# A change to a kernel

A Trainium2 kernel in Tile. Each change is traced through the code before it is run; then its result is given, and at the end why.

## The inputs

From the reference program:

~~~python
kernel_name = 'mk_hybrid_d1_jaxref_r8_64bb93'
~~~

The reference program's inputs, by name, type and shape:

~~~text
L0_attn_a_x: float32 [8, 512, 128]
L0_attn_a_Wq: float32 [128, 128]
L0_attn_a_Wk: float32 [128, 128]
L0_attn_a_Wv: float32 [128, 128]
L0_attn_a_Wb: float32 [16, 128]
L0_attn_a_Wo: float32 [128, 128]
L0_attn_a_conv_q: float32 [128, 4]
L0_attn_a_conv_k: float32 [128, 4]
L0_attn_a_conv_v: float32 [128, 4]
L0_attn_a_o_norm_w: float32 [8]
L0_attn_b_Wq: float32 [128, 128]
L0_attn_b_Wk: float32 [128, 128]
L0_attn_b_Wv: float32 [128, 128]
L0_attn_b_Wo: float32 [128, 128]
L0_attn_b_bo: float32 [128]
L0_ffn_Wg: float32 [128, 8]
L0_ffn_W1: float32 [8, 128, 256]
L0_ffn_W2: float32 [8, 256, 128]
~~~

## The kernel

This version passes the check below. Parts that the changes do not touch are left out, as marked.

~~~python
import math
import re
from contextlib import ExitStack
import concourse.bass as bass
import concourse.tile as tile
from concourse import mybir
from concourse.masks import make_identity
from concourse._compat import with_exitstack
F32 = mybir.dt.float32
BF16 = mybir.dt.bfloat16
I32 = mybir.dt.int32
AF = mybir.ActivationFunctionType
ALU = mybir.AluOpType
AX = mybir.AxisListType
PSUM = bass.MemoryType.PSUM
DRAM = bass.MemoryType.DRAM
P = 128
NH = 16
HD = 8
NB = 8
CH = 64
HB = 4
NE = 8
NF = 256
NBK = 15
V1 = HD + 1
TK = 4
SUB = 4
LANES = 4
LEAD = 4
WTS = 4
GENERAL = 5
SETS = 3
AHEAD = 8
BUSY = 0.7
SUMS_ON_POOL = ()
PREPARED_ON_POOL = ()
VALUES_ON_POOL = ()
ADDED_ON_PE = ()
AHEAD_OF = 0.0
PLANS = 4
FAVOURED = {}
DENSE = ('g6', 'f7', 'g7')
BIG = float(1 << 30)
LN_EPS = 1e-5
ATT_A_EPS = 1e-6
ATT_B_EPS = 1e-5
TABLES = ("exp", "silu", "sqrt")
TABLE_OF = {AF.Exp: "exp", AF.Tanh: "exp", AF.Silu: "silu", AF.Sqrt: "sqrt"}
class Event:
    at = None
    causes = ()
class Stream:
    def __init__(self, state, key, part, steps):
        self.state, self.key, self.part, self.steps = state, key, part, steps
        self.on = None
        self.done = self.spawned = 0
class Weaver:
    def __init__(self, chains, favoured):
        self.chains, self.favoured = chains, favoured
        self.clock = {}
        self.table = None
        self.stream = Stream(None, (), None, None)
        self.now, self.on, self.lag = 0.0, None, 0.0
        self.since, self.causes = 0.0, []
        self.live = []
        self.steps = []
        self.waiting = None
    def took(self, engine, us, lag=0.1, table=None, lands=0.0):
        start = max(self.clock.get(engine, 0.0), self.now if engine == self.on else self.seen())
        if table and table != self.table:
            self.table = table
            start += 1.3
        self.clock[engine] = start + us
        self.steps.append((engine, us, table, self.waited(engine), (self.stream.key, self.stream.done)))
        self.stream.done += 1
        self.now, self.on, self.lag = start + us + lands, engine, lag
        self.since, self.causes = self.now, [(len(self.steps) - 1, lands, lag, engine)]
    def waited(self, engine=None):
        moved = self.now - self.since
        return [(i, us + moved + (0.0 if on == engine else lag)) for i, us, lag, on in self.causes]
    def seen(self):
        return self.now + self.lag
    def goes_on(self, at):
        if at > self.seen():
            self.now, self.on, self.lag = at, None, 0.0
    def joins(self, at, causes):
# ... lines 88 to 94 left out
        for i, us, lag, on in self.causes + [(i, us, 0.0, None) for i, us in causes]:
# ... lines 96 to 98 left out
        self.since = self.now
    def state(self):
        return self.now, self.on, self.lag, self.since, self.causes
    def spawn(self, steps, part=None):
        ended = Event()
        def run():
            yield from steps
            ended.at, ended.causes = self.seen(), self.waited()
        of = self.stream
        self.live.append(Stream(self.state(), (of.key, of.spawned), part or of.part, run()))
        of.spawned += 1
        return ended
    def run(self):
        def start(s):
            at, was_on, lag = s.state[:3]
            if isinstance(s.on, Event):
                return max(at + lag, s.on.at)
            engine = "ACT" if s.on in TABLES else s.on
            at = max(at + (lag if was_on != engine else 0.0), self.clock.get(engine, 0.0))
            return at + (1.3 if s.on in TABLES and s.on != self.table else 0.0)
        def order(s):
            behind = self.chains.get((s.key, s.done), 0.0) + self.favoured.get(s.part, 0)
            return -behind, starts[s]
        while self.live:
# ... lines 123 to 126 left out
            one = min((s for s in able if starts[s] <= soon), key=order)
            if one.on == "PE" and self.waiting:
                self.waiting(starts[one] - self.clock.get("PE", 0.0))
            self.stream = one
# ... lines 131 to 140 left out
    def behind(self):
        length = [step[1] for step in self.steps]
        for n in range(len(length) - 1, -1, -1):
            for i, us in self.steps[n][3]:
                length[i] = max(length[i], self.steps[i][1] + us + length[n])
        return {step[4]: us for step, us in zip(self.steps, length)}
class Slots:
    def __init__(self, weaver, pool, shape, key, n, held=None):
        self.weaver, self.pool, self.shape, self.key, self.held = weaver, pool, shape, key, held
        self.free = [(0.0, i) for i in range(n)]
        self.freed = Event()
        self.causes = {i: () for i in range(n)}
        self.taken = {}
    def take(self, name):
        while not self.free:
            yield self.freed
        at, i = min(self.free)
        self.free.remove((at, i))
        self.weaver.joins(at, self.causes[i])
        if self.held:
            t = self.held[i]
        else:
            t = self.pool.tile(self.shape, F32, tag=f"{self.key}{i}", name=f"{self.key}_{name}")
        self.taken[id(t)] = t, i
        return t
    def give(self, t):
        _, i = self.taken.pop(id(t))
        self.free.append((self.weaver.seen(), i))
        self.causes[i] = self.freed.causes = self.weaver.waited()
        self.freed.at = self.weaver.seen()
        self.freed = Event()
class Shape:
    def __init__(self, shape):
        self.shape = tuple(shape)
    def __getitem__(self, index):
        index = index if isinstance(index, tuple) else (index,)
        kept = [
            len(range(*i.indices(n))) if isinstance(i, slice) else 1
            for i, n in zip(index, self.shape) if not isinstance(i, int)
        ]
        return Shape(kept + list(self.shape[len(index) :]))
    def rearrange(self, pattern, **sizes):
        old, new = (
            [part.strip("()").split() for part in re.findall(r"\(.*?\)|\w+", side)]
            for side in pattern.split("->")
        )
        for parts, n in zip(old, self.shape):
            known = math.prod(sizes[p] for p in parts if p in sizes)
            sizes.update({p: n // known for p in parts if p not in sizes})
        return Shape(math.prod(sizes[p] for p in parts) for parts in new)
    def unsqueeze(self, at):
        return Shape(self.shape[:at] + (1,) + self.shape[at:])
    def to_broadcast(self, shape):
        return Shape(shape)
class Quiet:
    def tile(self, shape, *args, **kw):
        return Shape(shape)
    def value_load(self, *args, **kw):
        return 0
    def __getattr__(self, name):
        return self
    def __call__(self, *args, **kw):
        return self
    def __enter__(self):
        return self
    def __exit__(self, *args):
        pass
class Timed:
    def __init__(self, weaver, engine, key):
        self.weaver, self.engine, self.key = weaver, engine, key
    def __getattr__(self, op):
        call = getattr(self.engine, op)
        def issue(*args, **kw):
            r = call(*args, **kw)
            self.weaver.took(*duration(self.key, op, args, kw))
            return r
        return issue
def free_size(ap):
    n = 1
    for d in ap.shape[1:]:
        n *= d
    return n
# ... lines 223 to 250 left out
def kernel_body(ctx: ExitStack, tc: tile.TileContext, *tensors: bass.AP):
    chains = {}
    for i in range(PLANS):
        weaver = Weaver(chains, {})
        with ExitStack() as nothing:
            merged(nothing, Quiet(), weaver, *(Shape(t.shape) for t in tensors))
        chains = {
            step: us if i == 0 else (us + chains.get(step, us)) / 2
            for step, us in weaver.behind().items()
        }
    merged(ctx, tc, Weaver(chains, FAVOURED), *tensors)
# ... lines 262 to 277 left out
):
    nc = tc.nc
    B, T, D = x.shape
    NCH = T // CH
    ND = NH * HD
    const = ctx.enter_context(tc.tile_pool(name="const", bufs=1))
    dram = ctx.enter_context(tc.tile_pool(name="dram", bufs=2, space=DRAM))
    xp = ctx.enter_context(tc.tile_pool(name="xp", bufs=LEAD + 2))
    work = ctx.enter_context(tc.tile_pool(name="work", bufs=1))
    small = ctx.enter_context(tc.tile_pool(name="small", bufs=1))
    pair = ctx.enter_context(tc.tile_pool(name="pair", bufs=2))
    slots = ctx.enter_context(tc.tile_pool(name="slots", bufs=1))
    ps = ctx.enter_context(tc.tile_pool(name="ps", bufs=1, space=PSUM))
    factors = ps.tile([P, 2, 2, SUB, TK, HD], F32, name="factors")
# ... lines 292 to 297 left out
    ones = const.tile([P, P], BF16, name="ones")
    nc.vector.memset(ones, 1.0)
    wa = const.tile([P, 3 * D + NH], F32, name="wa")
    nc.sync.dma_start(wa, a_wT)
    cw = const.tile([P, 3, 4], F32, name="cw")
    nc.scalar.dma_start(cw, a_conv)
    woa = const.tile([P, D], F32, name="woa")
    nc.scalar.dma_start(woa, a_woT)
    onw = const.tile([P, 1], F32, name="onw")
    nc.scalar.dma_start(onw, a_onorm)
    wg = const.tile([P, NE + 1], F32, name="wg")
    nc.scalar.dma_start(wg[:, 0:NE], f_wg)
    nc.vector.memset(wg[:, NE:], -(float(D) ** -1.5))
    w12 = dram.tile([NE, P, 2 * NF], F32, name="w12", bufs=1)
    wb = const.tile([P, 3 * D], F32, name="wb")
    wob = const.tile([P, D], F32, name="wob")
    bob = const.tile([1, D], F32, name="bob")
    ones1 = const.tile([1, P], F32, name="ones1")
    nc.vector.memset(ones1, 1.0)
    ident = const.tile([P, P], F32, name="ident")
    make_identity(nc, ident)
    centre = const.tile([P, P], F32, name="centre")
    nc.vector.tensor_scalar(centre, ident, 1.0 / D, None, ALU.subtract)
    squares = const.tile([P, D], BF16, name="squares")
    nc.vector.tensor_scalar(woa, woa, onw, None, ALU.mult)
    tri = const.tile([P, P], F32, name="tri")
# ... lines 324 to 328 left out
    hmask = const.tile([P, ND + NH], F32, name="hmask")
# ... lines 330 to 340 left out
    rank = const.tile([P, HB, NE], F32, name="rank")
    for e in range(NE):
        nc.vector.memset(rank[:, :, e : e + 1], float(NE - e))
    earlier = const.tile([P, P], BF16, name="earlier")
    below = const.tile([P, NE + 1, NE], F32, name="below")
    first = const.tile([1, NBK, NE - 1], F32, name="first")
    helds = [const.tile([P, HB + 1, NE], BF16, name=f"held_{i}") for i in range(SETS)]
    rows_by_expert = [
        [dram.tile([NBK * P, D], F32, name=f"{way}_{i}", bufs=1) for way in ("there", "back")]
        for i in range(SETS)
    ]
    def by_row(at):
        return None if isinstance(at, Shape) else bass.IndirectOffsetOnAxis(ap=at, axis=0)
    def blocks(rows):
        return rows.rearrange("(i p) d -> p i d", p=P)
    mhalf = const.tile([P, HB], F32, name="mhalf")
    nc.gpsimd.memset(mhalf, -0.5)
    wc = const.tile([P, 3, 4, D], F32, name="wc")
    late = const.tile([P, NB, 3], F32, name="late")
    nc.gpsimd.memset(late, 0.0)
    sbd = const.tile([P, NB, ND + NH], F32, name="sbd")
    v1s = [const.tile([P, ND + NH], F32, name=f"v1_{i}") for i in range(3)]
    for i in range(3):
        nc.gpsimd.memset(v1s[i][:, ND:], 1.0)
    def held_in(n, shape, key, pool_=slots):
        return Slots(weaver, pool_, shape, key, n)
    banks = held_in(GENERAL, [P, 512], "s", ps)
    long_banks = held_in(7 - GENERAL, [P, 512], "y", ps)
    ys = held_in(4, [P, NB, CH], "y")
    sts = held_in(2, [P, SUB + 1, TK + 1, HD, HD], "st")
    pjs = held_in(2, [P, SUB, TK, HD, V1], "pj")
    pos = held_in(2, [P, 2, SUB, HD, HD], "po")
    mns = held_in(2, [P, 2 * D], "mn")
    phs = held_in(3, [P, 2 * D], "ph")
    vs = Slots(weaver, None, None, "v", 3, v1s)
    kvs = held_in(2, [P, NH, HD, HD], "kv")
    qss = held_in(1, [P, (NH + 2) * HD * HD], "qs")
    qTs = held_in(2, [P, P], "qT")
    nds = held_in(2, [P, ND + NH], "nd")
    dns = held_in(2, [P, NH], "dn")
    xsTs = held_in(3, [P, HB * P], "xsT")
    hTs = held_in(3, [P, HB * P], "hT")
    ybs = held_in(2, [P, HB, D], "yb")
    xns = held_in(LANES + 1, [P, HB, D], "xn")
    ms = [held_in(3, [P, HB, D], f"m{i}") for i in range(SETS)]
    wts = held_in(SETS * WTS, [P, 2 * NF], "wt")
    ahead = [Slots(weaver, None, None, "ahead", AHEAD, list(range(AHEAD))) for _ in range(SETS)]
    sets = Slots(weaver, None, None, "set", SETS, list(range(SETS)))
    def loading_later_weights():
        for w, by in ((wb, b_wT), (wob, b_woT), (bob, b_bo)):
            yield "SP"
            sp.dma_start(w, by)
        fire("wb")
        zero = yield from ms[0].take("zero")
        yield "POOL"
        pool.memset(zero, 0.0)
        yield "POOL"
        pool.memset(earlier, 1.0)
        nc.gpsimd.affine_select(
            out=earlier, in_=earlier, compare_op=ALU.is_gt, fill=0.0, base=0, pattern=[[1, P]],
            channel_multiplier=-1,
        )
        nc.gpsimd.memset(below, 0.0)
        for e in range(1, NE + 1):
            nc.gpsimd.memset(below[:, e, 0:e], 1.0)
        for i in range(NBK):
            nc.gpsimd.memset(first[:, i, :], float(P * i))
        for held in helds:
            nc.gpsimd.memset(held[:, HB, :], 0.0)
        for half in range(2):
            es = slice(half * NE // 2, (half + 1) * NE // 2)
            for to, by in [(slice(0, NF), f_w1[es])] + [
                (slice(NF + f * D, NF + (f + 1) * D), f_w2[es, f * P : (f + 1) * P, :])
                for f in range(2)
            ]:
                yield "SP"
                sp.dma_start(w12[es, :, to], by)
                weaver.took("SP", 1.5)
        for xd, _ in rows_by_expert:
            for g in range(0, NBK, 4):
                n = min(4, NBK - g)
                yield "SP"
                sp.dma_start(blocks(xd)[:, g : g + n, :], zero[:, 0:n, :])
                weaver.now -= 2.6
        weaver.now += 2.6
        ms[0].give(zero)
# ... lines 427 to 445 left out
    def centred(w, n, name):
        pt = yield from banks.take(f"cw_{name}")
        yield "PE"
        pe.matmul(pt[:, 0:n], centre, w, start=True, stop=True)
        yield "ACT"
        act.copy(w, pt[:, 0:n])
        banks.give(pt)
    xts = {}
    done = {}
    def fired(*key):
        return done.setdefault(key, Event())
    def fire(*key):
        fired(*key).at, fired(*key).causes = weaver.seen(), weaver.waited()
    def all_of(events):
        for e in events:
            yield e
    def layer_norm(xt, name, tag):
        st = small.tile([P, HB, 6], F32, tag="st" + tag, name=f"st_{name}")
        mv = small.tile([P, HB, 2], F32, tag="mv" + tag, name=f"mv_{name}")
# ... lines 465 to 468 left out
        rs = small.tile([P, 2, HB], F32, tag="rs" + tag, name=f"rs_{name}")
# ... lines 470 to 475 left out
        xn = work.tile([P, HB, D], F32, tag="xn" + tag, name=f"xn_{name}")
# ... lines 477 to 483 left out
    def inverse_deviation(xt, mean, name, tag):
        ss = small.tile([P, HB], F32, tag="ss" + tag, name=f"ss_{name}")
# ... lines 486 to 491 left out
        rs = small.tile([P, HB], F32, tag="rs" + tag, name=f"rs_{name}")
# ... lines 493 to 497 left out
    def transposed(src, dst, name, n=HB):
        pt = yield from banks.take(f"pt_{name}")
        yield "PE"
        for j in range(n):
            pe.transpose(pt[:, j * P : (j + 1) * P], src[:, j, :], ident)
        yield "ACT"
        act.copy(dst[:, 0 : n * P], pt[:, 0 : n * P])
        banks.give(pt)
    def in_units(dram, c, i):
        return dram[:, c * CH : (c + 1) * CH, :].rearrange("(j i) t d -> i t j d", i=2)[i]
    NS = CH // TK
    ready = {}
    resident = []
    def prepare(c):
        n = f"a{c}"
        scr = dram.tile([3, NB, NH * HD, CH], F32, tag="scr", name=f"scr_{c}")
        scb = dram.tile([NB, NH, CH], F32, tag="scb", name=f"scb_{c}")
        xt = xp.tile([P, HB, D], F32, tag="x", name=f"x_{n}")
# ... lines 516 to 520 left out
        xnT = work.tile([P, NB, CH + 3], F32, tag="xnTa", name=f"xnT_{n}")
# ... lines 522 to 525 left out
        yield "ACT"
        act.copy(xnT[:, :, 0:3], late)
        act.copy(xnT[:, :, 3:], pt.rearrange("p (b t) -> p b t", b=NB))
        banks.give(pt)
        if c + 1 < NCH:
            yield "ACT"
            act.copy(late, xnT[:, :, CH:])
        if c >= 2:
            yield fired("delta", c - 2)
        qk = pair.tile([P, 2, HD, CH], F32, tag="qk", name=f"qk_{c}", bufs=1)
        vv = pair.tile([P, HD, CH], F32, tag="vv", name=f"vv_{c}", bufs=1)
        be = pair.tile([P, CH], F32, tag="be", name=f"be_{c}", bufs=1)
        kq = pair.tile([P, 2, CH, HD], F32, tag="kq", name=f"kq_{c}")
        sq = [pair.tile([P, CH, HD], F32, tag=f"t8{s}", name=f"sq_{c}_{s}", bufs=1) for s in range(2)]
        nrm = pair.tile([P, 2, CH], F32, tag="nrm", name=f"nrm_{c}")
        def beta():
            pb = yield from banks.take(f"pb_{n}")
            bt = yield from ys.take(f"bt_{n}")
            yield "PE"
            pe.matmul(pb[:NH, :], wa[:, 3 * D :], xnT[:, :, 3:], start=True, stop=True)
            yield "exp"
            act.activation(
                bt[:NH], pb[:NH, :].rearrange("p (b t) -> p b t", b=NB), AF.Tanh, scale=0.5
            )
            banks.give(pb)
            yield "SP"
            sp.dma_start(scb.rearrange("b h t -> h b t"), bt[:NH])
            ys.give(bt)
            yield "SP"
            sp.dma_start(be, scb.rearrange("b h t -> (b h) t"))
        def convolved(s):
            yield tapped[0]
            pp = yield from banks.take(f"pp_{n}_{s}")
            for k in range(4):
                yield "PE"
                pe.matmul(
                    pp, wc[:, s, k, :], xnT[:, :, k : k + CH], start=(k == 0), stop=(k == 3)
                )
            y = yield from ys.take(f"{n}_{s}")
            yield "silu"
            act.activation(y, pp.rearrange("p (b t) -> p b t", b=NB), AF.Silu)
            banks.give(pp)
            yield "SP"
            sp.dma_start(scr[s].rearrange("b c t -> c b t"), y)
            ys.give(y)
            yield "SP"
            sp.dma_start(
                qk[:, s] if s < 2 else vv, scr[s].rearrange("b (h d) t -> (b h) d t", d=HD)
            )
            if s < 2:
                yield "ACT"
                act.activation(sq[s].rearrange("p t d -> p d t"), qk[:, s], AF.Square)
                weaver.took("ACT", 0.55)
                yield "ACT"
                act.copy(kq[:, s].rearrange("p t d -> p d t"), qk[:, s])
                weaver.took("ACT", 0.55)
        landed = [spawn(convolved(1)), spawn(convolved(2)), spawn(beta()), spawn(convolved(0))]
        qn, kn = kq[:, 0], kq[:, 1]
        def norms(s):
            yield landed[0 if s else 3]
            yield "DVE"
            dve.tensor_reduce(nrm[:, s], sq[s], AX.X, ALU.add)
            yield "DVE"
            dve.tensor_scalar(nrm[:, s], nrm[:, s], ATT_A_EPS * ATT_A_EPS, None, ALU.max)
        of_queries = spawn(norms(0))
        yield from norms(1)
        rk = pair.tile([P, CH], F32, tag="rk", name=f"rk_{c}", bufs=1)
        yield "sqrt"
        act.activation(rk, nrm[:, 1], AF.Sqrt, scale=4.0)
        yield "DVE"
        dve.reciprocal(rk, rk)
        br = pair.tile([P, CH], F32, tag="br", name=f"br_{c}", bufs=1)
        yield landed[2]
        yield "DVE"
        dve.scalar_tensor_tensor(br, be, 1.0, rk, ALU.add, ALU.mult)
        dve.scalar_tensor_tensor(rk, br, -2.0, rk, ALU.mult, ALU.mult)
        yield "DVE"
        W = pair.tile([P, CH, 2 * HD], F32, tag="W", name=f"W_{c}")
        dve.tensor_tensor(W[:, :, 0:HD], kn, rk.unsqueeze(2).to_broadcast([P, CH, HD]), ALU.mult)
        yield landed[1]
        yield "POOL" if c in VALUES_ON_POOL else "DVE"
        (pool if c in VALUES_ON_POOL else dve).tensor_tensor(
            W[:, :, HD:].rearrange("p t m -> p m t"), vv,
            br.unsqueeze(1).to_broadcast([P, HD, CH]), ALU.mult,
        )
        steps = "p (s i) d -> p s i d"
        W4, k4, q4 = (t.rearrange(steps, i=TK) for t in (W, kn, qn))
        W2, k2 = (t.rearrange(steps, i=2) for t in (W, kn))
        NP = CH // 2
        spare = pair.tile([P, CH, HD], F32, tag="t81", name=f"spare_{c}", bufs=1)
        w01 = spare.rearrange("p t d -> p (t d)").rearrange("p (s d) -> p s d", s=NP)
        pr = spare[:, 0:NP]
        kk = pair.tile([P, CH], F32, tag="kk", name=f"kk_{c}", bufs=1)
        yield "DVE"
        dve.tensor_tensor(pr, W2[:, :, 1, 0:HD], k2[:, :, 0, :], ALU.mult)
        yield "DVE"
        dve.tensor_reduce(kk[:, 0:NP], pr, AX.X, ALU.add)
        yield "DVE"
        dve.tensor_tensor(
            w01, W2[:, :, 0, :], kk[:, 0:NP].unsqueeze(2).to_broadcast([P, NP, 2 * HD]), ALU.mult
        )
        yield "DVE"
        dve.tensor_tensor(W2[:, :, 1, :], W2[:, :, 1, :], w01, ALU.add)
        pr = spare.rearrange("p (s i j) d -> p s i j d", i=2, j=2)
        for i in range(2):
            yield "DVE"
            dve.tensor_tensor(
                pr[:, :, i], k4[:, :, 0:2, :],
                W4[:, :, 2 + i, 0:HD].unsqueeze(2).to_broadcast([P, NS, 2, HD]), ALU.mult,
            )
        kk2 = kk.rearrange("p (s i j) -> p s i j", i=2, j=2)
        yield "DVE"
        dve.tensor_reduce(kk2, pr, AX.X, ALU.add)
        taken = spare.rearrange("p (s i w) d -> p s i (w d)", i=2, w=2)
        for j in range(2):
            yield "POOL" if c in PREPARED_ON_POOL else "DVE"
            (pool if c in PREPARED_ON_POOL else dve).tensor_tensor(
                taken, W4[:, :, j, :].unsqueeze(2).to_broadcast([P, NS, 2, 2 * HD]),
                kk2[:, :, :, j].unsqueeze(3).to_broadcast([P, NS, 2, 2 * HD]), ALU.mult,
            )
            yield "DVE"
            dve.tensor_tensor(W4[:, :, 2:4, :], W4[:, :, 2:4, :], taken, ALU.add)
        qks = pair.tile([P, TK, NS], F32, tag="qk0", name=f"qk0_{c}")
        def of_q():
            yield of_queries
            pq = pair.tile([P, CH, HD], F32, tag="t80", name=f"pq_{c}", bufs=1)
            pq = pq.rearrange("p (i s) d -> p i s d", i=TK)
            for to, i, j in ((0, 0, 0), (1, 1, 1), (2, 1, 0), (3, 2, 3)):
                yield "POOL"
                pool.tensor_tensor(pq[:, to], q4[:, :, i, :], k4[:, :, j, :], ALU.mult)
            yield "DVE"
            dve.tensor_reduce(qks, pq, AX.X, ALU.add)
        products = spawn(of_q())
        ready[c] = W4, k4, q4, nrm, qks
        fire("ready", c)
        yield products
    tapped = []
    def preparing():
# ... lines 664 to 671 left out
                def centring():
                    yield from centred(wg[:, 0:NE], NE, "wg")
                    yield fired("wb")
                    yield from centred(wb, 3 * D, "wb")
# ... lines 676 to 680 left out
        t = pair.tile([P, 2, HD, CH], F32, tag="qk", name="wqk", bufs=1)
        flat += [t[:, i].rearrange("p d t -> p (d t)") for i in range(2)]
        for i in range(2):
            t = pair.tile([P, CH, HD], F32, tag=f"t8{i}", name=f"w8{i}", bufs=1)
            flat.append(t.rearrange("p t d -> p (t d)"))
        for e in range(NE):
            yield "SP"
            sp.dma_start(flat[e][:, 0 : 2 * NF], w12[e])
            weaver.now -= 2.6
        weaver.now += 8.0
        yield from all_of([spawn(centred(flat[e][:, 0:NF], NF, f"w1_{e}")) for e in range(NE)])
        resident.extend(flat)
        fire("resident")
    oTs = {}
    def projections(c, g, Wp):
        pj = yield from pjs.take(f"{c}_{g}")
        Wk = factors[:, g % 2, 0]
        def values():
            yield "ACT"
            act.copy(Wk, Wp[:, g * SUB : (g + 1) * SUB, :, 0:HD])
            yield "ACT"
            act.copy(pj[:, :, :, :, HD], Wp[:, g * SUB : (g + 1) * SUB, :, HD:])
        return pj, Wk, spawn(values(), ("values",))
    def recurring():
        after = yield from sts.take("0_0")
        nc.vector.memset(after[:, 0, TK], 0.0)
        for c in range(NCH):
            yield ("recur", c)
            yield fired("ready", c)
            if c >= 3:
                yield fired("added", c - 3)
            Wp, knp, qnp, nrm, qk = ready.pop(c)
            vns = []
            o = pair.tile([P, CH, HD], F32, tag="o", name=f"o_{c}")
            op = o.rearrange("p (s i) m -> p s i m", i=TK)
            summed = []
            next_pj, next_Wk, next_values = yield from projections(c, 0, Wp)
            for g in range(NS // SUB):
                s0 = g * SUB
                st = after
                last = c + 1 == NCH and g + 1 == NS // SUB
                if not last:
                    after = yield from sts.take(f"{c}_{g + 1}")
                pj = next_pj
                yield next_values
                Wk = next_Wk
                vg = factors[:, g % 2, 1]
                if g + 1 < NS // SUB:
                    next_pj, next_Wk, next_values = yield from projections(c, g + 1, Wp)
                for s in range(SUB):
                    S = st[:, s, TK]
                    yield "DVE"
                    dve.tensor_tensor(
                        pj[:, s, :, :, 0:HD],
                        S.unsqueeze(1).to_broadcast([P, TK, HD, HD]),
                        Wk[:, s].unsqueeze(2).to_broadcast([P, TK, HD, HD]),
                        ALU.mult,
                    )
                    yield "DVE"
                    dve.tensor_reduce(vg[:, s], pj[:, s], AX.X, ALU.add)
                    yield "DVE"
                    dve.tensor_tensor(
                        st[:, s, 0:TK],
                        vg[:, s].unsqueeze(3).to_broadcast([P, TK, HD, HD]),
                        knp[:, s0 + s].unsqueeze(2).to_broadcast([P, TK, HD, HD]),
                        ALU.mult,
                    )
                    terms = st[:, s].rearrange("p i m d -> p m d i")
                    yield "DVE"
                    if s + 1 < SUB or last:
                        dve.tensor_reduce(st[:, s + 1, TK], terms, AX.X, ALU.add)
                        weaver.took("DVE", 0.2)
                    else:
                        dve.tensor_reduce(after[:, 0, TK], terms, AX.X, ALU.add)
                        weaver.took("DVE", 0.2)
                pjs.give(pj)
                def outputs(
                    st=st, c=c, g=g, s0=s0, op=op, qnp=qnp, vns=vns, vg=vg,
                    copied=None if last else after
                ):
                    def keep():
                        weaver.goes_on(weaver.now + 2.0)
                        if c > 0:
                            yield fired("vn", c - 1)
                        if not vns:
                            vns.append(pair.tile([P, NS, TK, HD], F32, tag="vn", name=f"vn_{c}", bufs=1))
                        yield "ACT"
                        act.copy(vns[0][:, s0 : s0 + SUB], vg)
                    kept = spawn(keep())
                    if copied is not None:
                        yield "POOL"
                        pool.tensor_copy(st[:, SUB, TK], copied[:, 0, TK])
                    def output(i):
                        po = yield from pos.take(f"{c}_{g}_{i}")
                        for j in range(2):
                            yield "POOL"
                            pool.tensor_tensor(
                                po[:, j], st[:, i : i + SUB, TK],
                                qnp[:, s0 : s0 + SUB, 2 * i + j, :].unsqueeze(2)
                                .to_broadcast([P, SUB, HD, HD]),
                                ALU.mult,
                            )
                        to = op[:, s0 : s0 + SUB, 2 * i : 2 * i + 2, :].rearrange("p s j m -> p j s m")
                        if c in SUMS_ON_POOL:
                            for w in (4, 2, 1):
                                a, b = po[:, :, :, :, 0:w], po[:, :, :, :, w : 2 * w]
                                yield "POOL"
                                if w > 1:
                                    pool.tensor_tensor(a, a, b, ALU.add)
                                else:
                                    pool.tensor_tensor(
                                        to, po[:, :, :, :, 0], po[:, :, :, :, 1], ALU.add
                                    )
                        else:
                            yield "DVE"
                            dve.tensor_reduce(to, po, AX.X, ALU.add)
                        pos.give(po)
                    yield from all_of([spawn(output(i)) for i in range(2)] + [kept])
                    sts.give(st)
                summed.append(spawn(outputs(), ("outputs",)))
            fire("recurred", c)
            fire("tail", c)
            spawn(ending(c, vns, o, op, nrm, qk, summed), ("ending",))
    def ending(c, vns, o, op, nrm, qk, summed):
        by = [qk[:, i].unsqueeze(2).to_broadcast([P, NS, HD]) for i in range(TK)]
        yield from all_of(summed)
        if c > 0:
            yield fired("delta", c - 1)
        vn = vns[0]
        oc = pair.tile([P, NS, TK, HD], F32, tag="so", name=f"oc_{c}", bufs=1)
        yield "DVE"
        dve.tensor_tensor(
            oc[:, :, 0:2, :], vn[:, :, 0:2, :],
            qk[:, 0:2].rearrange("p i s -> p s i").unsqueeze(3).to_broadcast([P, NS, 2, HD]),
            ALU.mult,
        )
# ... lines 817 to 822 left out
        so = pair.tile([P, CH, HD], F32, tag="so", name=f"so_{c}", bufs=1)
        yield "ACT"
        act.activation(so, o, AF.Square)
        rms = pair.tile([P, CH], F32, tag="rms", name=f"rms_{c}", bufs=1)
        yield "DVE"
        dve.tensor_reduce(rms, so, AX.X, ALU.add)
        dve.scalar_tensor_tensor(rms, nrm[:, 0], ATT_A_EPS * HD * HD, rms, ALU.mult, ALU.add)
        yield "sqrt"
        act.activation(rms, rms, AF.Sqrt, scale=1.0 / HD)
        yield "DVE"
        dve.reciprocal(rms, rms)
        on = pair.tile([P, HD, CH], F32, tag="so", name=f"on_{c}", bufs=1)
        dve.tensor_tensor(
            on.rearrange("p m t -> p t m"), o, rms.unsqueeze(2).to_broadcast([P, CH, HD]), ALU.mult
        )
        if c >= 2:
            yield fired("added", c - 2)
        sco = dram.tile([NB, NH * HD, CH], F32, tag="sco", name=f"sco_{c}")
        yield "SP"
        sp.dma_start(sco.rearrange("b (h m) t -> (b h) m t", m=HD), on)
        oT = work.tile([P, NB, CH], F32, tag="oT", name=f"oT_{c}", bufs=2)
        yield "SP"
# ... lines 845 to 847 left out
    def all_experts(xt, xnT, wk, hots, name, tag, m_):
        cb = small.tile([P, HB, NE], F32, tag="base" + tag, name=f"cb_{name}")
        yield "DVE"
        dve.tensor_tensor(
            hots, hots, wk.unsqueeze(3).to_broadcast([P, 2, HB, NE]), ALU.mult
        )
        dve.tensor_tensor(
# ... lines 855 to 857 left out
        scw = dram.tile([NE, HB * P], F32, tag="scw", name=f"scw_{name}")
        def spread():
# ... lines 860 to 862 left out
            cT = small.tile([HB * NE, P], F32, tag="cT", name=f"cT_{name}", bufs=2)
            yield "ACT"
            act.copy(cT, pt[0 : HB * NE, 0:P])
            banks.give(pt)
            yield "SP"
# ... lines 868 to 892 left out
        py = yield from long_banks.take(f"py_{name}")
# ... lines 894 to 906 left out
            def second(i=i, e=e, f=f, ph=ph, hT=hT, before=summed):
                yield "ACT"
                act.activation(hT, ph, AF.Relu)
                banks.give(ph)
                if before:
                    yield before
                yield "PE"
                pe.matmul(
                    py, resident[e][:, NF + f * D : NF + (f + 1) * D], hT,
                    start=(i == 0), stop=(i == 2 * NE - 1),
                )
                hTs.give(hT)
# ... lines 919 to 933 left out
    def moe(xt, name, tag):
# ... lines 935 to 940 left out
        held, m_ = helds[own], ms[own]
# ... lines 942 to 949 left out
        def tl(key):
            return small.tile(shape, F32, tag=key + tag, name=f"{key}_{name}")
        def row(key):
            return small.tile([P, HB], F32, tag=key + tag, name=f"{key}_{name}")
        def over_experts(r):
            return r.unsqueeze(2).to_broadcast(shape)
        lg = pl[:, 0 : HB * (NE + 1)].rearrange("p (b e) -> p b e", b=HB)[:, :, 0:NE]
        mean = small.tile([P, HB], F32, tag="mean" + tag, name=f"mean_{name}")
# ... lines 958 to 960 left out
        def deviation(tag=tag):
            scales["rs"] = yield from inverse_deviation(xt, mean, name, tag)
        scaling = spawn(deviation())
        hots = small.tile([P, 2, HB, NE], F32, tag="hots" + tag, name=f"hots_{name}")
        def first_of_largest(p, k):
            m, hot = row(f"m{k}"), hots[:, k]
            yield "DVE"
            dve.tensor_reduce(m, p, AX.X, ALU.max)
            dve.tensor_tensor(hot, p, over_experts(m), ALU.is_ge)
            dve.tensor_tensor(hot, hot, rank, ALU.mult)
            r = row(f"r{k}")
            yield "DVE"
            dve.tensor_reduce(r, hot, AX.X, ALU.max)
            dve.tensor_tensor(hot, hot, over_experts(r), ALU.is_equal)
            return m
# ... lines 976 to 985 left out
        wk = small.tile([P, 2, HB], F32, tag="wk" + tag, name=f"wk_{name}")
# ... lines 987 to 1008 left out
        def count():
            yield "PE"
            pe.matmul(pc, earlier, held, start=True, stop=False)
            for b in range(HB):
                pe.matmul(
                    pc[:, b + 1 :, :], ones, held[:, b : b + 1, :].to_broadcast([P, HB - b, NE]),
                    start=False, stop=(b == HB - 1),
                )
        def weigh():
            yield from relative()
            shift = small.tile([P, 2, HB], F32, tag="shift" + tag, name=f"shift_{name}")
# ... lines 1020 to 1036 left out
        up = small.tile([P, NE], F32, tag="up" + tag, name=f"up_{name}")
        yield "DVE"
        dve.tensor_scalar(up, pc[:, HB, :], P / 2 - 0.5, BIG, ALU.add, ALU.add)
        upto = small.tile([P, NE + 1, NE], F32, tag="upto", name=f"upto_{name}", bufs=2)
# ... lines 1041 to 1043 left out
        off = small.tile([P, NE + 1], F32, tag="off" + tag, name=f"off_{name}")
# ... lines 1045 to 1052 left out
        rowf = small.tile([P, 2 * HB], F32, tag="rowf" + tag, name=f"rowf_{name}")
        dve.tensor_reduce(rowf, hots.rearrange("p k b e -> p (k b) e"), AX.X, ALU.add)
        rows = small.tile([P, 2 * HB], I32, tag="rows" + tag, name=f"rows_{name}")
        loaded, turns = {}, {}
        def weights():
            ended = small.tile([1, NBK, NE - 1], F32, tag="ended" + tag, name=f"ended_{name}")
            ef = small.tile([1, NBK], F32, tag="ef" + tag, name=f"ef_{name}")
            ei = small.tile([1, NBK], I32, tag="ei" + tag, name=f"ei_{name}")
# ... lines 1061 to 1099 left out
        weaver.now = there
        xsTs_ = {}
        def sorted_rows(g):
            n = min(4, NBK - g)
            xs = yield from m_.take(f"xs_{name}_{g}")
            yield "SP"
            sp.dma_start(xs[:, 0:n, :], blocks(xd)[:, g : g + n, :])
            xsT = yield from xsTs.take(f"{name}_{g}")
            yield from transposed(xs, xsT, f"{name}_{g}", n)
            m_.give(xs)
            xsTs_[g] = xsT
# ... lines 1111 to 1151 left out
            def put(g=g, n=n, py=py):
                yb = yield from ybs.take(f"{name}_{g}")
                yield "ACT"
                act.copy(yb[:, 0:n, :], py[:, 0 : n * P].rearrange("p (b d) -> p b d", b=n))
                long_banks.give(py)
                yield "SP"
                sp.dma_start(blocks(yd)[:, g : g + n, :], yb[:, 0:n, :])
                ybs.give(yb)
# ... lines 1160 to 1172 left out
            def add(g=g, back=back):
                weaver.goes_on(back)
                yield "DVE"
                dve.tensor_tensor(xt, xt, g, ALU.add)
                m_.give(g)
# ... lines 1178 to 1181 left out
        po = yield from banks.take(f"po_{name}")
# ... lines 1183 to 1238 left out
        def by_q(g):
            pc = yield from banks.take(f"pc_{n}_{g}")
            yield "PE"
            pe.matmul(pc, tri, kvf[:, g * 512 : (g + 1) * 512], start=True, stop=True)
            yield "DVE"
            dve.tensor_tensor(
                qs[:, g * 512 : (g + 1) * 512].rearrange("p (h e d) -> p h e d", h=nh, e=HD),
                pc.rearrange("p (h e d) -> p h e d", h=nh, e=HD),
                q[:, g * nh : (g + 1) * nh].unsqueeze(2).to_broadcast([P, nh, HD, HD]),
                ALU.mult,
            )
            banks.give(pc)
        def by_q_itself():
            pk = yield from banks.take(f"pk_{n}")
            yield "PE"
            pe.matmul(pk[:, 0:D], tri, ph[:, D:], start=True, stop=True)
            yield "DVE"
            dve.tensor_tensor(qs[:, 1024:], pk[:, 0:D], ph[:, 0:D], ALU.mult)
            banks.give(pk)
        def turn():
            yield from transposed(ph.rearrange("p (i d) -> p i d", i=2), qT, f"q_{n}", 1)
# ... lines 1260 to 1296 left out
        def keep():
            if c + 1 < NCH:
                sb = sbd[:, 2 * j : 2 * j + 2, :]
                for i in range(2):
                    rows = slice(i * CH, (i + 1) * CH)
                    pu = yield from banks.take(f"pu_{n}_{i}")
                    yield "PE"
                    pe.matmul(
                        pu[:, 0 : ND + NH], ph[rows, D:], v1[rows], start=True, stop=(c == 0)
                    )
                    if c > 0:
                        pe.matmul(pu[:, 0 : ND + NH], ident, sb[:, i], start=False, stop=True)
                    yield "DVE"
                    dve.tensor_tensor(sb[:, i], pu[:, 0 : ND + NH], hmask, ALU.mult)
                    banks.give(pu)
                fire("state", c, j)
            phs.give(ph)
            vs.give(v1)
        spawn(keep())
    def linear_attention(c, xt, tag):
# ... lines 1317 to 1326 left out
        mean = small.tile([P, HB], F32, tag="mean" + tag, name=f"mean_{n}")
# ... lines 1328 to 1331 left out
        nrs = small.tile([P, HB], F32, tag="nrs" + tag, name=f"nrs_{n}")
# ... lines 1333 to 1335 left out
        yield from all_of([spawn(attend(c, j, xnT, rs, nrs, att)) for j in range(HB)])
# ... lines 1337 to 1357 left out
    def keep_busy(gap):
        if gap < 0.6 or not banks.free:
            return
        at, i = min(banks.free)
        gap -= max(0.0, at - weaver.clock.get("PE", 0.0))
        n = int(BUSY * gap / 0.22)
        if n > 0:
            banks.free.remove((at, i))
            pt = ps.tile([P, 4, P], F32, tag=f"s{i}", name="busy")
# ... lines 1367 to 1373 left out
    weaver.waiting = keep_busy
# ... lines 1375 to 1380 left out
_OUTS = [((8, 512, 128), "float32")]
def kernel(**inputs):
# ... lines 1383 to 1389 left out
    laid = {
# ... lines 1391 to 1394 left out
        "a_onorm": _np.tile(g[a + "o_norm_w"], NH)[:, None],
# ... lines 1396 to 1404 left out
    for name, v in laid.items():
        v = _np.ascontiguousarray(v)
        arrays[f"in_{name}_dram"] = v
        args.append(nc.dram_tensor(f"in_{name}_dram", v.shape, _mybir.dt.from_np(v.dtype), kind="ExternalInput").ap())
    for i, (shape, dtype) in enumerate(_OUTS):
        dt = _mybir.dt.from_np(_np.dtype(dtype))
        args.append(nc.dram_tensor(f"out_{i}_dram", shape, dt, kind="ExternalOutput").ap())
# ... lines 1412 to 1416 left out
~~~

## The check

Each version is built for the chip and then run in the instruction-level simulator with its race detector on. The run must end, and the outputs must be finite and agree with the reference within bounds. A version can fail by a data race, a semaphore race, a deadlock, NaN or inf, wrong values, a read of memory that it has not written, or a refusal by the build. The simulator fills memory that was never written with NaN and refuses most reads of bytes that still belong to an earlier tile. Tile gives a tile its slot at its first write; tiles of one tag take their slots in the order in which the code first writes them, while other ready work may be reordered; a deadlock over slots is found when the kernel is built. The race detector takes semaphore waits and drains, with what follows from them, as order. Queue order serves between TensorE's matmuls and transposes, except in the row-tile case below; on another engine it does not order a compute instruction's write after an earlier compute instruction's read, whatever the distance. It also counts as data races, when nothing orders them, two engines on one PSUM bank and 32-partition quadrant, reads included; two matmuls from different row tiles of one tiling mode into one bank and quadrant; and two Pool instructions in which different Q7 cores both read or both write the same 16 partitions, the cores being counted from each operand's start partition. A wait on an engine's compute instruction covers its earlier compute instructions. Most reads of SBUF or PSUM bytes last written under another tensor's name are refused, padding included.

## Change 1, to the kernel above

~~~diff
--- before.py
+++ after.py
@@ -40,6 +40,7 @@
 AHEAD_OF = 0.0
 PLANS = 4
 FAVOURED = {}
+FORMS = "AABBCCAA"
 DENSE = ('g6', 'f7', 'g7')
 BIG = float(1 << 30)
 LN_EPS = 1e-5
@@ -367,7 +368,7 @@
     banks = held_in(GENERAL, [P, 512], "s", ps)
     long_banks = held_in(7 - GENERAL, [P, 512], "y", ps)
     ys = held_in(4, [P, NB, CH], "y")
-    sts = held_in(2, [P, SUB + 1, TK + 1, HD, HD], "st")
+    sts = held_in(2, [P, SUB + 1, (TK + 1) * HD * HD], "st")
     pjs = held_in(2, [P, SUB, TK, HD, V1], "pj")
     pos = held_in(2, [P, 2, SUB, HD, HD], "po")
     mns = held_in(2, [P, 2 * D], "mn")
@@ -383,7 +384,7 @@
     ybs = held_in(2, [P, HB, D], "yb")
     xns = held_in(LANES + 1, [P, HB, D], "xn")
     ms = [held_in(3, [P, HB, D], f"m{i}") for i in range(SETS)]
-    wts = held_in(SETS * WTS, [P, 2 * NF], "wt")
+    wts = held_in(SETS * WTS - 1, [P, 2 * NF], "wt")
     ahead = [Slots(weaver, None, None, "ahead", AHEAD, list(range(AHEAD))) for _ in range(SETS)]
     sets = Slots(weaver, None, None, "set", SETS, list(range(SETS)))
     def loading_later_weights():
@@ -536,6 +537,9 @@
         vv = pair.tile([P, HD, CH], F32, tag="vv", name=f"vv_{c}", bufs=1)
         be = pair.tile([P, CH], F32, tag="be", name=f"be_{c}", bufs=1)
         kq = pair.tile([P, 2, CH, HD], F32, tag="kq", name=f"kq_{c}")
+        kt = None
+        if FORMS[c] != "A":
+            kt = pair.tile([P, NS, HD, TK], F32, tag="kt", name=f"kt_{c}", bufs=1)
         sq = [pair.tile([P, CH, HD], F32, tag=f"t8{s}", name=f"sq_{c}_{s}", bufs=1) for s in range(2)]
         nrm = pair.tile([P, 2, CH], F32, tag="nrm", name=f"nrm_{c}")
         def beta():
@@ -579,6 +583,12 @@
                 yield "ACT"
                 act.copy(kq[:, s].rearrange("p t d -> p d t"), qk[:, s])
                 weaver.took("ACT", 0.55)
+                if s and kt is not None:
+                    yield "ACT"
+                    act.copy(
+                        kt.rearrange("p s d i -> p d s i"),
+                        qk[:, s].rearrange("p d (s i) -> p d s i", i=TK),
+                    )
         landed = [spawn(convolved(1)), spawn(convolved(2)), spawn(beta()), spawn(convolved(0))]
         qn, kn = kq[:, 0], kq[:, 1]
         def norms(s):
@@ -604,10 +614,16 @@
         dve.tensor_tensor(W[:, :, 0:HD], kn, rk.unsqueeze(2).to_broadcast([P, CH, HD]), ALU.mult)
         yield landed[1]
         yield "POOL" if c in VALUES_ON_POOL else "DVE"
-        (pool if c in VALUES_ON_POOL else dve).tensor_tensor(
-            W[:, :, HD:].rearrange("p t m -> p m t"), vv,
-            br.unsqueeze(1).to_broadcast([P, HD, CH]), ALU.mult,
-        )
+        if c % 2:
+            (pool if c in VALUES_ON_POOL else dve).tensor_tensor(
+                W[:, :, HD:].rearrange("p t m -> p m t"), vv,
+                br.unsqueeze(1).to_broadcast([P, HD, CH]), ALU.mult,
+            )
+        else:
+            (pool if c in VALUES_ON_POOL else dve).tensor_tensor(
+                W[:, :, HD:], vv.rearrange("p m t -> p t m"),
+                br.unsqueeze(2).to_broadcast([P, CH, HD]), ALU.mult,
+            )
         steps = "p (s i) d -> p s i d"
         W4, k4, q4 = (t.rearrange(steps, i=TK) for t in (W, kn, qn))
         W2, k2 = (t.rearrange(steps, i=2) for t in (W, kn))
@@ -656,7 +672,7 @@
             yield "DVE"
             dve.tensor_reduce(qks, pq, AX.X, ALU.add)
         products = spawn(of_q())
-        ready[c] = W4, k4, q4, nrm, qks
+        ready[c] = W4, k4, q4, nrm, qks, kt
         fire("ready", c)
         yield products
     tapped = []
@@ -701,15 +717,20 @@
             yield "ACT"
             act.copy(pj[:, :, :, :, HD], Wp[:, g * SUB : (g + 1) * SUB, :, HD:])
         return pj, Wk, spawn(values(), ("values",))
+    def state(st, form):
+        if form == "B":
+            return st.rearrange("p s (m d i) -> p s m d i", m=HD, d=HD)[:, :, :, :, TK]
+        return st[:, :, TK * HD * HD :].rearrange("p s (m d) -> p s m d", d=HD)
     def recurring():
         after = yield from sts.take("0_0")
-        nc.vector.memset(after[:, 0, TK], 0.0)
+        nc.vector.memset(state(after, FORMS[0])[:, 0], 0.0)
         for c in range(NCH):
             yield ("recur", c)
             yield fired("ready", c)
             if c >= 3:
                 yield fired("added", c - 3)
-            Wp, knp, qnp, nrm, qk = ready.pop(c)
+            Wp, knp, qnp, nrm, qk, kt = ready.pop(c)
+            form = FORMS[c]
             vns = []
             o = pair.tile([P, CH, HD], F32, tag="o", name=f"o_{c}")
             op = o.rearrange("p (s i) m -> p s i m", i=TK)
@@ -725,10 +746,14 @@
                 yield next_values
                 Wk = next_Wk
                 vg = factors[:, g % 2, 1]
+                if form != "A":
+                    vg = vg.rearrange("p s i m -> p s (i m)").rearrange("p s (m i) -> p s i m", i=TK)
+                last_of_unit = g + 1 == NS // SUB
+                next_form = FORMS[c + 1] if last_of_unit and not last else form
                 if g + 1 < NS // SUB:
                     next_pj, next_Wk, next_values = yield from projections(c, g + 1, Wp)
                 for s in range(SUB):
-                    S = st[:, s, TK]
+                    S = state(st, form)[:, s]
                     yield "DVE"
                     dve.tensor_tensor(
                         pj[:, s, :, :, 0:HD],
@@ -738,25 +763,48 @@
                     )
                     yield "DVE"
                     dve.tensor_reduce(vg[:, s], pj[:, s], AX.X, ALU.add)
+                    n_terms = TK + 1 if form == "B" else TK
+                    terms = st[:, s, 0 : n_terms * HD * HD]
                     yield "DVE"
-                    dve.tensor_tensor(
-                        st[:, s, 0:TK],
-                        vg[:, s].unsqueeze(3).to_broadcast([P, TK, HD, HD]),
-                        knp[:, s0 + s].unsqueeze(2).to_broadcast([P, TK, HD, HD]),
-                        ALU.mult,
-                    )
-                    terms = st[:, s].rearrange("p i m d -> p m d i")
+                    if form == "A":
+                        dve.tensor_tensor(
+                            terms.rearrange("p (i m d) -> p i m d", i=TK, m=HD),
+                            vg[:, s].unsqueeze(3).to_broadcast([P, TK, HD, HD]),
+                            knp[:, s0 + s].unsqueeze(2).to_broadcast([P, TK, HD, HD]),
+                            ALU.mult,
+                        )
+                    else:
+                        dve.tensor_tensor(
+                            terms.rearrange("p (m d i) -> p m d i", m=HD, d=HD)[:, :, :, 0:TK],
+                            vg[:, s].rearrange("p i m -> p m i").unsqueeze(2)
+                            .to_broadcast([P, HD, HD, TK]),
+                            kt[:, s0 + s].unsqueeze(1).to_broadcast([P, HD, HD, TK]),
+                            ALU.mult,
+                        )
+                    if s + 1 < SUB or last:
+                        to = state(st, form)[:, s + 1]
+                    else:
+                        to = state(after, next_form)[:, 0]
                     yield "DVE"
-                    if s + 1 < SUB or last:
-                        dve.tensor_reduce(st[:, s + 1, TK], terms, AX.X, ALU.add)
+                    if form == "A":
+                        dve.tensor_reduce(
+                            to, st[:, s].rearrange("p (i m d) -> p m d i", i=TK + 1, m=HD), AX.X, ALU.add
+                        )
                         weaver.took("DVE", 0.2)
+                    elif form == "B":
+                        dve.tensor_reduce(
+                            to, terms.rearrange("p (m d i) -> p m d i", m=HD, d=HD), AX.X, ALU.add
+                        )
                     else:
-                        dve.tensor_reduce(after[:, 0, TK], terms, AX.X, ALU.add)
-                        weaver.took("DVE", 0.2)
+                        part = small.tile([P, HD, HD], F32, tag="part", name=f"part_{c}_{g}_{s}")
+                        dve.tensor_reduce(
+                            part, terms.rearrange("p (m d i) -> p m d i", m=HD, d=HD), AX.X, ALU.add
+                        )
+                        dve.tensor_tensor(to, part, S, ALU.add)
                 pjs.give(pj)
                 def outputs(
                     st=st, c=c, g=g, s0=s0, op=op, qnp=qnp, vns=vns, vg=vg,
-                    copied=None if last else after
+                    form=form, next_form=next_form, copied=None if last else after
                 ):
                     def keep():
                         weaver.goes_on(weaver.now + 2.0)
@@ -769,13 +817,13 @@
                     kept = spawn(keep())
                     if copied is not None:
                         yield "POOL"
-                        pool.tensor_copy(st[:, SUB, TK], copied[:, 0, TK])
+                        pool.tensor_copy(state(st, form)[:, SUB], state(copied, next_form)[:, 0])
                     def output(i):
                         po = yield from pos.take(f"{c}_{g}_{i}")
                         for j in range(2):
                             yield "POOL"
                             pool.tensor_tensor(
-                                po[:, j], st[:, i : i + SUB, TK],
+                                po[:, j], state(st, form)[:, i : i + SUB],
                                 qnp[:, s0 : s0 + SUB, 2 * i + j, :].unsqueeze(2)
                                 .to_broadcast([P, SUB, HD, HD]),
                                 ALU.mult,
@@ -832,9 +880,14 @@
         yield "DVE"
         dve.reciprocal(rms, rms)
         on = pair.tile([P, HD, CH], F32, tag="so", name=f"on_{c}", bufs=1)
-        dve.tensor_tensor(
-            on.rearrange("p m t -> p t m"), o, rms.unsqueeze(2).to_broadcast([P, CH, HD]), ALU.mult
-        )
+        if c % 2:
+            dve.tensor_tensor(
+                on.rearrange("p m t -> p t m"), o, rms.unsqueeze(2).to_broadcast([P, CH, HD]), ALU.mult
+            )
+        else:
+            dve.tensor_tensor(
+                on, o.rearrange("p t m -> p m t"), rms.unsqueeze(1).to_broadcast([P, HD, CH]), ALU.mult
+            )
         if c >= 2:
             yield fired("added", c - 2)
         sco = dram.tile([NB, NH * HD, CH], F32, tag="sco", name=f"sco_{c}")
~~~

### Trace

1. The hunks, in order.
- `FORMS = "AABBCCAA"`: one letter per unit c.
- `sts`: tile now [P, 5, 320] instead of [P, 5, 5, 8, 8]; tags st0, st1 keep 6400 bytes.
- `wts`: 12 slots to 11, 2048 bytes each.
- `prepare`: new tile `kt` [P, 16, 8, 4] F32, `bufs=1`, only for c = 2..5; a second ACT copy fills it from `qk[:, 1]`.
- Value half of W: odd c as before, even c with loops swapped.
- `ready` carries `kt`.
- `state(st, form)`: a new view of the state inside st.
- `recurring`: memset, S, vg, terms and the reduction by form; new tile `part` [P, 8, 8] in `small`.
- `outputs`: Pool copy and Pool products through `state`.
- `ending`: `on` with loops swapped for even c.

2. Does FORMS cover all indices? T is 512 and CH is 64, so NCH = 8 and FORMS has 8 letters. `FORMS[c + 1] if last_of_unit and not last` reads at most FORMS[7], since `last` guards c = 7. No overrun.

3. State layout. Forms A and C: `st[:, :, 256:]`, 64 floats per row, (m d). Form B: a row of 320 is (m d i) with i = 5, state at i = 4, step 5. The memset on `after` uses FORMS[0] = A: row 0, floats 256..319, exactly what group 0 reads as S.

4. Form A by hand, c = 0, g = 0, s = 0. The product writes `terms`, floats 0..255 as (i m d), i = 4. The reduction reads `st[:, s]` as (i m d) with i = 5: 0..255 just written, 256..319 the state. The result goes to row 1's 256..319. At s = 3 it goes to `state(after, next_form)[:, 0]`. The same bytes as before the change.

5. Form B, c = 2. n_terms is 5, so `terms` is all 320 floats. The product writes `[:, :, :, 0:TK]`, i = 0..3; i = 4 is the state. The reduction over five reads every float, all written. Is row 0 written in B layout at the entry? At c = 1, g = 3, s = 3, next_form = FORMS[2] = B, so `to` is B's strided view of `after`. From c = 3 to c = 4, next_form = C puts the state at 256..319. No gap of unwritten floats.

6. Form C, c = 4. `terms` is 0..255 as (m d i), i = 4; the product covers it all. `part` is written by the reduction, then `to = part + S`; S is floats 256..319 of the same row, not overlapped by the terms. `part` has one slot: each reuse follows the add that reads it, with the wait generated by the framework. At c = 5, g = 3, next_form = A, the same place as C. Right values.

7. The arithmetic index order. vg for B and C is a flat 32 seen as (m i) and permuted to (i, m), so `tensor_reduce(vg[:, s], pj[:, s])` still gives element (i, m). In the product, vg goes back to (m, i), broadcast over d; `kt[:, s0 + s]` is (d, i), broadcast over m. kt is filled by `"p s d i -> p d s i"` from `"p d (s i)"`, so kt[s, d, i] = k at time 4s+i. Product (m, d, i) = v[i, m] * k[i, d], the old term. `keep` copies the permuted vg into `vns` in (s, i, m) order, which agrees with what `ending` reads.

8. Operand legality. Broadcast products iterate over at most three free dims ([8, 8, 4], [4, 8, 8]), as the earlier ones did. vg sits in `factors`, one 2 KiB bank; writes are F32, and each VectorE product has one PSUM input (Wk or vg) beside an SBUF one, within the Trainium skill's PSUM page limit of one PSUM tensor input. Pool touches only st, qnp, po: SBUF.

9. Is a vg buffer overwritten before `keep` reads it, now that timings move? Group g+2 uses the same half. Group g+1 first takes the st for g+2; with two slots that needs `sts.give(st)` of group g, and that comes after `all_of([... ] + [kept])`. So keep(g) is issued before vg(g+2). Closed by that give.

10. Is the Pool copy of row SUB ordered? `state(st, form)[:, SUB]` reads `state(copied, next_form)[:, 0]`, written by the group's last DVE operation, issued before `outputs` is spawned. Products with i = 1 read rows 1..4, all written. The row-0 state of `after` is not overwritten during its life, as B's product skips i = 4.

11. kt and its single slot. kt_3's first write is in `convolved(1)` of prepare(3), started once `fired("delta", 1)`, while recurrence 2 still reads kt_2 in the issue order. Can that lock? kt_3's copy waits for the release of kt_2, which follows the last product of recurrence 2. Recurrence 2 needs, among other things, ready(2), the st, pj and po slots, `factors`, and ACT's projection copies. Other ready ACT work may go ahead of the blocked copy. What stands behind kt_3's copy: recurrence 3, and the release of qk_3, needed by qk_4, whose prepare waits on delta 2, after recurrence 2. Nothing of recurrence 2 is there, so no cycle appears. The same holds for kt_4 against recurrence 3 and kt_5 against recurrence 4.

12. Is kt written before its first read in issue order? The copy is inside `convolved(1)`; `norms(1)` yields `landed[0]`, which ends after it; `fire("ready", c)` is later still. Yes, and under the same tile name. In form A, kt is None and not touched.

13. The 11 wt slots. The takes are in `weights` and `expert`; they and the gives are left out. Before, 12 slots served three sets with up to 8 ahead each, 24, so takers already had to wait. Whether 11 can starve a set cannot be read here.

14. Space. kt adds 16*8*4*4 = 2048 bytes per partition, one wt slot gives back 2*256*4 = 2048, and part adds 256. The growth is 256 bytes; the total cannot be formed from the printed lines.

15. The even-c swaps. W[:, :, HD:] is [64, 8] from `vv` as (t m) times `br.unsqueeze(2)`: br[t] * vv[m, t], as before. `on[m, t] = o[t, m] * rms[t]`: the same. No new bytes are read.

16. The planning pass. `Shape.rearrange` solves `"p s (m d i)"` with m = d = 8 to i = 5, and `"p s (m i)"` with i = 4 to m = 8; integer indexing drops the last dim. `state` shadows nothing that the printed lines use. The helper `duration` is left out.

17. Weighing. No fault was met. The riskiest new access is the kt slot shared by neighbouring units; it is closed because recurrence c needs nothing that stands behind the copy of kt for c+1. What remains is the small growth in space and the lost wt slot, both resting on unprinted lines. The forms alternate by unit as if to compare speeds, yet each gives the right sums. The forecast is a pass.

Verdict before the run: it passes the check (chance of passing: 80 in 100).

### Result

The version deadlocked.

~~~text
DeadlockException: Deadlock detected!
Tile kt_3_1850 (needed by I-2145, InstTensorCopy from kernel.py::215) is waiting for a slot of tag 'kt' of pool 'pair' (bufs=1); all of that tag's slots are held by kt_2_1158.
Tile wt_f1_11_2334 (needed by I-2341, InstDMACopy from kernel.py::215) is waiting for a slot of tag 'wt4' of pool 'slots' (bufs=1); all of that tag's slots are held by wt_f1_0_1984.
If the tiles on a line above must be live at the same time, raise bufs= for their tag or give some of them another tag.
  line 1465, in kernel: with _tile.TileContext(nc) as tc:
~~~

## Trying a fix

The message's first line says that `kt_3`'s first write, I-2145, an ACT copy, waits for the only `kt` slot, held by `kt_2`. That slot frees only after recurrence 2's last product. `prepare(3)` waits for `fired("delta", 1)` alone, so the copy is issued while reads of `kt_2` are still unissued. Recurrence 2 also needs later ACT copies from `projections`. Most likely these stand behind the blocked copy, closing the cycle that step 11 ruled out. The second line, `wt_f1_11` behind `wt_f1_0`, likely follows: `wts.take` needs an earlier `give`, and the experts' `Relu` runs on ACT. The line at fault is `bufs=1` on `kt`. Two slots match `W` and `kq`: `kt_4` then reuses `kt_2`'s slot after `fired("delta", 2)`. One more `wt` slot pays the 2048 bytes. `part` is written and read in sequence.

~~~diff
--- before.py
+++ after.py
@@ -385,5 +385,5 @@
     xns = held_in(LANES + 1, [P, HB, D], "xn")
     ms = [held_in(3, [P, HB, D], f"m{i}") for i in range(SETS)]
-    wts = held_in(SETS * WTS - 1, [P, 2 * NF], "wt")
+    wts = held_in(SETS * WTS - 2, [P, 2 * NF], "wt")
     ahead = [Slots(weaver, None, None, "ahead", AHEAD, list(range(AHEAD))) for _ in range(SETS)]
     sets = Slots(weaver, None, None, "set", SETS, list(range(SETS)))
@@ -540,5 +540,5 @@
         kt = None
         if FORMS[c] != "A":
-            kt = pair.tile([P, NS, HD, TK], F32, tag="kt", name=f"kt_{c}", bufs=1)
+            kt = pair.tile([P, NS, HD, TK], F32, tag="kt", name=f"kt_{c}")
         sq = [pair.tile([P, CH, HD], F32, tag=f"t8{s}", name=f"sq_{c}_{s}", bufs=1) for s in range(2)]
         nrm = pair.tile([P, 2, CH], F32, tag="nrm", name=f"nrm_{c}")
~~~

With two slots, `kt_3` takes the free one, and `kt_4` and `kt_5` are issued only after every read of `kt_2` and `kt_3` has been issued, so no write waits for a later reader. Space stays as in the failing version: 2048 bytes more for `kt`, 2048 less for `wt`. The risk is ten `wt` slots for three sets, whose takers are partly left out. It looks small. Chance of passing: 82 in 100.

The patched version passed the check.

The pass shows that no wait for a slot closes a cycle any more; the patched version was not run on a chip. The patch cures the fault for the check and gives up one more `wt` slot. No run tested two `kt` slots with `SETS * WTS - 1`, so the need to give up that slot is unproven, as is the ACT order called likely. "waits for `fired("delta", 1)` alone" is too strong: `convolved` also has `yield tapped[0]`. The forecast guessed at the left-out line that fires `delta`. The printed `Relu` belongs to `all_experts`, which reads `resident` weights; the lines that use the `wt` tiles are left out, so how their wait hangs on that of `kt` is inferred.

## Why change 1 failed

The rule, from the code: a tile that lives from `prepare(c)` through recurrence c needs two slots if its next write is not to wait for reads that are still unissued, because the gate `fired("delta", c - 2)` lies two units back. Before the change no `kt` existed, and `kq` and `W`, which the recurrence reads, took the two slots that `pair` gives by default. That the next user of a slot is issued after its last reader rests on the left-out line that fires `delta`, most likely in `ending` after `summed`.

On a chip. The build stops while the instructions are being ordered, so no program exists and nothing reaches a chip.

The trace in hindsight. Step 11 went wrong. It listed "ACT's projection copies" among recurrence 2's needs, then concluded "Nothing of recurrence 2 is there". It assumed that "Other ready ACT work may go ahead of the blocked copy"; likely it could not here, so the cycle was not ruled out.

The neighbours showed the mismatch: `kq`, `nrm`, `W` and `qk0`, which the recurrence or `ending` reads, carry no `bufs=1`, whereas `vv`, `be` and `rk` carry it and are last used inside `prepare`.

The closing "The same holds for kt_4 against recurrence 3 and kt_5 against recurrence 4" falls with it (not run). Step 17 repeated the claim as the line that closes the riskiest access. Step 13 left the `wt` count open; the patched version has fewer slots and passes, so the count alone is not the fault. The arithmetic of steps 4 to 7 and 14 holds.

To carry over. When a change adds a tile that one pipelined stage writes and a later stage reads, compare its `bufs` with how many units the writer's gate lets it run ahead of the last reader. Do not close a slot wait by reordering unless the code shows that the engine's order is not fixed.
